# A change to a kernel

A Trainium2 kernel in Tile for eight cores. Each change is traced through the code before it is run; then its result is given, and at the end why.

## The inputs

From the reference program:

~~~python
kernel_name = 'mk_decoder_preln_d1_seqx_r4_095a4c'
~~~

The reference program's inputs, by name, type and shape, before any split over the cores:

~~~text
x: bfloat16 [4, 1024, 256]
ctx_1024: bfloat16 [4, 77, 256]
L0_attn_qkv_w: bfloat16 [768, 256]
L0_attn_qkv_b: bfloat16 [768]
L0_attn_out_w: bfloat16 [256, 256]
L0_attn_out_b: bfloat16 [256]
L0_xattn_Wq: bfloat16 [256, 256]
L0_xattn_bq: bfloat16 [256]
L0_xattn_Wk: bfloat16 [256, 256]
L0_xattn_bk: bfloat16 [256]
L0_xattn_Wv: bfloat16 [256, 256]
L0_xattn_bv: bfloat16 [256]
L0_xattn_Wo: bfloat16 [256, 256]
L0_xattn_bo: bfloat16 [256]
L0_ffn_W_router: bfloat16 [256, 8]
L0_ffn_b_router: bfloat16 [8]
L0_ffn_W1: bfloat16 [8, 256, 1024]
L0_ffn_b1: bfloat16 [8, 1024]
L0_ffn_W2: bfloat16 [8, 1024, 256]
L0_ffn_b2: bfloat16 [8, 256]
~~~

## The kernel

This version passes the check below.

~~~python
import ml_dtypes
import numpy as np
import concourse.bass as bass
from concourse import mybir
from concourse.kernels.custom_comms.mesh import tile_mesh_allgather_device
from contextlib import ExitStack
BF = mybir.dt.bfloat16
F32 = mybir.dt.float32
AF = mybir.ActivationFunctionType
OP = mybir.AluOpType
AX = mybir.AxisListType
D, H, DH = 256, 16, 16
S, SQ, CTX = 1024, 512, 77
NE, FF = 8, 1024
I32 = mybir.dt.int32
PSUM = bass.MemoryType.PSUM
CHUNKS = ((0, 256), (256, 256))
def input_shard_spec():
    return {
        "x": (("core_a", "core_b"), None, None),
        "ctx_1024": (("core_a", "core_b"), None, None),
    }
def _tables():
    il = np.arange(128)
    q = np.zeros((128, SQ))
    kown = np.zeros((128, SQ))
    koth = np.zeros((2, 128, SQ))
    for j in range(4):
        for qb in range(4):
            sl = slice(128 * qb, 128 * qb + 128)
            q[32 * j + 16 + qb, sl] = 1
            q[32 * j + 20 + qb, sl] = 1
            q[32 * j + 24 + qb, sl] = il
            for lb in range(4):
                kl = slice(128 * lb, 128 * lb + 128)
                for tab, dist in ((kown, lb - qb), (koth[0], lb + 4 - qb), (koth[1], lb - 4 - qb)):
                    s = np.sign(dist)
                    tab[32 * j + 16 + qb, kl] = -4 * 128 * abs(dist)
                    tab[32 * j + 20 + qb, kl] = -4 * s * il
                    tab[32 * j + 24 + qb, kl] = 4 * s
        kown[32 * j + 28 : 32 * j + 30] = 1
        koth[:, 32 * j + 28 : 32 * j + 30] = 1
    slope = np.zeros((128, 4))
    for t in range(4):
        for j in range(4):
            slope[32 * j + 16 : 32 * j + 28, t] = 0.5 ** (4 * t + j)
            slope[32 * j + 28 : 32 * j + 32, t] = 1
    dist = np.abs(il[:, None] - il[None, :]).astype(np.float32)
    selb = np.zeros((128, 128))
    for j in range(4):
        selb[32 * j + 16, 32 * j : 32 * j + 32] = 1
    return q, kown, koth, slope, dist, selb
def kernel(tc, ins, outs):
    nc = tc.nc
    ins = {k: v[:] for k, v in ins.items()}
    out = outs[0][:].rearrange("b s d -> (b s) d")
    bf = lambda a: np.ascontiguousarray(a).astype(ml_dtypes.bfloat16)
    tq, tko, tkx, tslope, tdist, tselb = _tables()
    c_id = nc.inline_tensor(bf(np.eye(128)), name="c_id")
    c_q = nc.inline_tensor(bf(tq), name="c_q")
    c_ko = nc.inline_tensor(bf(tko), name="c_ko")
    c_kx = nc.inline_tensor(bf(tkx), name="c_kx")
    c_sl = nc.inline_tensor(tslope.astype(np.float32), name="c_sl")
    c_selb = nc.inline_tensor(bf(tselb), name="c_selb")
    def nosync(a, b):
        tc.add_manual_dep(a.ins, b.ins.name, mybir.DependencyInfo(mybir.DependencyClass.NoSync, mybir.DependencyReason.DATA), reason="order")
    def sync(a, b):
        tc.add_manual_dep(a.ins, b.ins.name, mybir.DependencyInfo(mybir.DependencyClass.Sync, mybir.DependencyReason.DATA), reason="order")
    with ExitStack() as es:
        cst = es.enter_context(tc.tile_pool(name="cst", bufs=1))
        wk = es.enter_context(tc.tile_pool(name="wk", bufs=2))
        pp = es.enter_context(tc.tile_pool(name="pp", bufs=8))
        ps2 = es.enter_context(tc.tile_pool(name="ps2", bufs=3, space=PSUM))
        ps1 = es.enter_context(tc.tile_pool(name="ps1", bufs=1, space=PSUM))
        def C(shape, dt, name):
            return cst.tile(shape, dt, name=name)
        def big(shape, dt, name):
            return ps2.tile(shape, dt, name=name, tag="sp")
        def pt(shape, dt, name):
            return ps1.tile(shape, dt, name=name, tag="ps1")
        def order(insts):
            for a, b in zip(insts, insts[1:]):
                nosync(b, a)
        xt = C([128, 8, D], BF, "xt")
        wqkv = C([128, 6, D], BF, "wqkv")
        ident = C([128, 128], BF, "ident")
        qtab = C([128, SQ], BF, "qtab")
        ktab = C([128, 2, SQ], BF, "ktab")
        slope = C([128, 4], F32, "slope")
        x = ins["x"]
        half = nc.sync.snap(nc.sync.partition_id() % 2)
        order([
            nc.sync.dma_start(xt[:, 0:4, :], x[0, bass.ds(half * 512, 512), :].rearrange("(t p) d -> p t d", p=128)),
            nc.sync.dma_start(xt[:, 4:8, :], x[0, bass.ds((1 - half) * 512, 512), :].rearrange("(t p) d -> p t d", p=128)),
            nc.sync.dma_start(ktab[:, 1, :], c_kx[bass.ds(half, 1)].rearrange("o p s -> p (o s)")),
        ])
        order([
            nc.scalar.dma_start(ident[:], c_id[:]),
            nc.scalar.dma_start(wqkv[:], ins["L0_attn_qkv_w"].rearrange("(i p) d -> p i d", p=128)),
            nc.scalar.dma_start(qtab[:], c_q[:]),
            nc.scalar.dma_start(ktab[:, 0, :], c_ko[:]),
        ])
        rq = C([128, 128], BF, "rq")
        nc.vector.memset(rq[0:32, :], 0.0)
        qb = ins["L0_attn_qkv_b"].rearrange("(t j w e) -> t j w e", t=4, j=4, w=3)
        disti = C([128, 128], I32, "disti")
        dist = C([128, 128], F32, "dist")
        order([
            nc.gpsimd.iota(disti[:], [[1, 128]], base=0, channel_multiplier=-1),
            nc.gpsimd.dma_start(rq[0:4, :].rearrange("t (j e) -> t j e", j=4)[:, :, 0:16], qb[:, :, 0, :]),
            nc.gpsimd.dma_start(slope[:], c_sl[:]),
            nc.gpsimd.dma_start(rq[4:8, :].rearrange("t (j e) -> t j e", j=4)[:, :, 0:16], qb[:, :, 2, :]),
        ])
        di = nc.vector.scalar_tensor_tensor(dist[:], disti[:], -1.0, disti[:], OP.mult, OP.max)
        wqT = C([128, 2, H, 32], BF, "wqT")
        wkT = C([128, 2, H, 32], BF, "wkT")
        wvT = C([128, 2, H, DH], BF, "wvT")
        vaug = C([128, 8, H, 32], BF, "vaug")
        nc.gpsimd.memset(wqT[:, :, :, 16:32], 0.0)
        nc.gpsimd.memset(wkT[:, :, :, 16:32], 0.0)
        nc.gpsimd.memset(vaug[:, :, :, 16:32], 1.0)
        def rsqrt(mv, n, tag):
            v = wk.tile([128, n], F32, name=tag + "v", tag="rs_v")
            y = wk.tile([128, n], F32, name=tag + "y", tag="rs_y")
            a = wk.tile([128, n], F32, name=tag + "a", tag="rs_a")
            u = wk.tile([128, n], F32, name=tag + "u", tag="rs_u")
            nc.vector.tensor_scalar(v[:], mv[:, :, 1], 1e-5, None, OP.add)
            nc.vector.tensor_scalar(y[:].bitcast(I32), v[:].bitcast(I32), -0.5, 1597463007.0, OP.mult, OP.add)
            nc.vector.tensor_scalar(a[:], v[:], -0.5, None, OP.mult)
            for _ in range(2):
                nc.vector.tensor_tensor(u[:], y[:], y[:], OP.mult)
                nc.vector.tensor_tensor(u[:], u[:], a[:], OP.mult)
                nc.vector.scalar_tensor_tensor(y[:], u[:], 1.5, y[:], OP.add, OP.mult)
            return y
        def layernorm(src, n, name, ps, norm, evac, dstT):
            st = wk.tile([128, n, 6], F32, name=name + "_st", tag="ln_st")
            mv = wk.tile([128, n, 2], F32, name=name + "_mv", tag="ln_mv")
            for i in range(n):
                nc.vector.bn_stats(st[:, i, :], src(i))
            for i in range(n):
                nc.vector.bn_aggr(mv[:, i, :], st[:, i, :])
            rs = rsqrt(mv, n, name)
            if "s" in norm:
                nb = wk.tile([128, n], F32, name=name + "_nb", tag="ln_nb")
                nc.vector.scalar_tensor_tensor(nb[:], mv[:, :, 0], -1.0, rs[:], OP.mult, OP.mult)
            xn = wk.tile([128, n, D], BF, name=name + "_xn", tag="ln_xn")
            p = ps([128, 2, n * 128], BF, name + "_T")
            for i in range(n):
                if norm[i] == "v":
                    nc.vector.tensor_scalar(xn[:, i, :], src(i), mv[:, i, 0:1], rs[:, i : i + 1], OP.subtract, OP.mult)
                else:
                    nc.scalar.activation(xn[:, i, :], src(i), AF.Identity, bias=nb[:, i : i + 1], scale=rs[:, i : i + 1])
                for c in range(2):
                    nc.tensor.transpose(p[:, c, 128 * i : 128 * i + 128], xn[:, i, 128 * c : 128 * c + 128], ident[:])
            w = n * 128 // len(evac)
            for j, e in enumerate(evac):
                (nc.vector.tensor_copy if e == "v" else nc.scalar.copy)(dstT[:, :, w * j : w * j + w], p[:, :, w * j : w * j + w])
            return xn
        ex = C([128, H, 128], BF, "ex")
        def ex_heads(t):
            for h in range(4 * t, 4 * t + 4):
                nc.scalar.activation(ex[:, h, :], dist[:], AF.Exp, scale=-(0.5**h))
        ex_heads(0)
        for c in range(2):
            p = big([128, 6 * 128], BF, "wT")
            for i in range(6):
                nc.tensor.transpose(p[:, 128 * i : 128 * i + 128], wqkv[:, i, 128 * c : 128 * c + 128], ident[:])
            pv = p[:].rearrange("p (h w e) -> p h w e", h=H, w=3)
            nc.scalar.copy(wqT[:, c, :, 0:16], pv[:, :, 0, :])
            nc.scalar.copy(wkT[:, c, :, 0:16], pv[:, :, 1, :])
            nc.scalar.copy(wvT[:, c], pv[:, :, 2, :])
        qcol = C([128, 4], F32, "qcol")
        vcolb = C([128, 4], BF, "vcolb")
        p = pt([128, 32], BF, "rqT")
        nc.tensor.transpose(p[:], rq[0:32, :], ident[0:32, 0:32])
        nc.scalar.copy(qcol[:], p[:, 0:4])
        nc.scalar.copy(vcolb[:], p[:, 4:8])
        qT = C([128, 4, SQ], BF, "qT")
        kT = C([128, 4, 2, 512], BF, "kT")
        xnT = C([128, 2, S], BF, "xnT")
        def prep_q(t, lo=0, n=512, ps=None):
            p = (ps or pt)([128, n], F32, "qp")
            for c in range(2):
                nc.tensor.matmul(p[:], wqT[:, c, 4 * t : 4 * t + 4, :].rearrange("p h e -> p (h e)"), xnT[:, c, lo : lo + n], start=c == 0, stop=c == 1)
            nc.vector.scalar_tensor_tensor(qT[:, t, lo : lo + n], p[:], qcol[:, t : t + 1], qtab[:, lo : lo + n], OP.add, OP.add)
        def prep_k(t, hf, lo=0, n=512, ps=None):
            p = (ps or pt)([128, n], F32, "kp")
            for c in range(2):
                nc.tensor.matmul(p[:], wkT[:, c, 4 * t : 4 * t + 4, :].rearrange("p h e -> p (h e)"), xnT[:, c, 512 * hf + lo : 512 * hf + lo + n], start=c == 0, stop=c == 1)
            nc.vector.scalar_tensor_tensor(kT[:, t, hf, lo : lo + n], ktab[:, hf, lo : lo + n], slope[:, t : t + 1], p[:], OP.mult, OP.add)
        def prep_v(kb, ps=None, cp=None):
            p = (ps or pt)([128, 2, 256], F32, "vp")
            for i in range(2):
                for c in range(2):
                    nc.tensor.matmul(p[:, i, :], xnT[:, c, 128 * (kb + i) : 128 * (kb + i) + 128], wvT[:, c].rearrange("p h e -> p (h e)"), start=c == 0, stop=c == 1)
            (cp or nc.vector.tensor_copy)(vaug[:, kb : kb + 2, :, 0:16], p[:].rearrange("p i (h e) -> p i h e", h=H))
        layernorm(lambda i: xt[:, i, :], 4, "ln1a", big, "vvss", "vs", xnT[:, :, 0:512])
        prep_q(0, 0, 256, big)
        prep_k(0, 0, 0, 256, big)
        prep_k(0, 0, 256, 256, big)
        prep_v(0, big, nc.scalar.copy)
        prep_v(2, pt, nc.scalar.copy)
        layernorm(lambda i: xt[:, 4 + i, :], 4, "ln1b", pt, "ssss", "sv", xnT[:, :, 512:1024])
        warm = C([128, 512], BF, "warm")
        nc.vector.memset(warm[:], 1.0)
        wps = ps1.tile([128, 512], F32, name="wps", tag="acc")
        for _ in range(16):
            nc.tensor.matmul(wps[:], warm[:, 0:128], warm[:], start=True, stop=True)
        rows = C([128, 128], BF, "rows")
        nc.vector.memset(rows[:], 0.0)
        selb = C([128, 128], BF, "selb")
        outb1 = C([1, D], BF, "outb1")
        brb = C([128, NE], BF, "brb")
        bo1 = C([1, D], BF, "bo1")
        woutr = C([128, 2, D], BF, "woutr")
        xw = {n: C([128, 2, D], BF, "x" + n) for n in ("Wq", "Wk", "Wv", "Wo")}
        ctxr = C([CTX, D], BF, "ctxr")
        wrt = C([128, 2, NE], BF, "wrt")
        b2t = C([NE, D], BF, "b2t")
        ones1 = C([1, 128], BF, "ones1")
        nc.gpsimd.memset(ones1[:], 1.0)
        w1 = C([128, NE, 2, FF], BF, "w1")
        w2 = C([128, NE, 8, D], BF, "w2")
        def late_loads(after):
            ld = [
                (selb[:], c_selb[:]),
                (woutr[:], ins["L0_attn_out_w"].rearrange("(c p) d -> p c d", p=128)),
                (xw["Wo"][:], ins["L0_xattn_Wo"].rearrange("(c p) d -> p c d", p=128)),
                (ctxr[:], ins["ctx_1024"][0]),
                (xw["Wk"][:], ins["L0_xattn_Wk"].rearrange("(c p) d -> p c d", p=128)),
                (xw["Wq"][:], ins["L0_xattn_Wq"].rearrange("(c p) d -> p c d", p=128)),
                (xw["Wv"][:], ins["L0_xattn_Wv"].rearrange("(c p) d -> p c d", p=128)),
                (rows[0:64, :], ins["L0_ffn_b1"].rearrange("e (c f) -> (e c) f", f=128)),
            ]
            ld += [(rows[64 + 2 * i : 66 + 2 * i, :], ins["L0_xattn_" + n].rearrange("(c f) -> c f", f=128)) for i, n in enumerate(("bq", "bk", "bv"))]
            ld += [
                (outb1[:], ins["L0_attn_out_b"].partition_broadcast(1)),
                (bo1[:], ins["L0_xattn_bo"].partition_broadcast(1)),
                (brb[:], ins["L0_ffn_b_router"].partition_broadcast(128)),
                (wrt[:], ins["L0_ffn_W_router"].rearrange("(c p) e -> p c e", p=128)),
                (b2t[:], ins["L0_ffn_b2"]),
            ]
            for e in range(NE):
                ld.append((w1[:, e], ins["L0_ffn_W1"][e].rearrange("(c p) f -> p c f", p=128)))
                ld.append((w2[:, e], ins["L0_ffn_W2"][e].rearrange("(c p) d -> p c d", p=128)))
            prev = None
            for d, s in ld:
                a = nc.sync.dma_start(d, s)
                sync(a, after)
                if prev is not None:
                    nosync(a, prev)
                prev = a
        woT = C([128, 4, 2, 128], BF, "woT")
        xWoT = C([128, 2, D], BF, "xWoT")
        gT = C([128, 2, CTX], BF, "gT")
        kbr = C([1, CTX], BF, "kbr")
        vo = C([CTX, D], BF, "vo")
        outr = C([1, D], BF, "outr")
        cols = C([128, 72], F32, "cols")
        colsb = C([128, 72], BF, "colsb")
        b1c = lambda e, f: cols[:, e * 8 + f : e * 8 + f + 1]
        bqc = lambda c: colsb[:, 64 + c : 65 + c]
        bkc = lambda c: colsb[:, 66 + c : 67 + c]
        bvc = lambda c: colsb[:, 68 + c : 69 + c]
        def late_weights():
            wop = C([128, 2, 4, 4, 32], BF, "wop")
            nc.gpsimd.memset(wop[:], 0.0)
            for c in range(2):
                nc.gpsimd.tensor_copy(wop[:, c, :, :, 0:16], woutr[:, c, :].rearrange("p (t j e) -> p t j e", t=4, j=4))
            for t in range(4):
                p = pt([128, 256], BF, "wT2")
                for i in range(2):
                    nc.tensor.transpose(p[:, 128 * i : 128 * i + 128], wop[:, i, t].rearrange("p j e -> p (j e)"), ident[:])
                nc.vector.tensor_copy(woT[:, t].rearrange("p c o -> p (c o)"), p[:])
                yield
            p = pt([1, D], F32, "obp")
            for t in range(4):
                nc.tensor.matmul(p[:], vcolb[:, t : t + 1], woT[:, t].rearrange("p c o -> p (c o)"), start=t == 0, stop=t == 3)
            nc.vector.tensor_tensor(outr[:], p[:], outb1[:], OP.add)
            yield
            p = pt([128, 128], BF, "rowsT")
            nc.tensor.transpose(p[:], rows[:], ident[:])
            nc.vector.tensor_copy(cols[:], p[:, 0:72])
            nc.vector.tensor_copy(colsb[:], p[:, 0:72])
            yield
            p = pt([128, 2, 256], BF, "wT2")
            for c in range(2):
                for i in range(2):
                    nc.tensor.transpose(p[:, c, 128 * i : 128 * i + 128], xw["Wo"][:, i, 128 * c : 128 * c + 128], ident[:])
            nc.vector.tensor_copy(xWoT[:], p[:])
            yield
            ctxT = C([128, 2, CTX], BF, "ctxT")
            p = pt([128, 2, CTX + 1], BF, "ctxp")
            for c in range(2):
                nc.tensor.transpose(p[:, c, 0:CTX], ctxr[:, 128 * c : 128 * c + 128], ident[0:CTX, 0:CTX])
            nc.vector.tensor_copy(ctxT[:], p[:, :, 0:CTX])
            yield
            mT = C([128, 2, D], BF, "mT")
            nT = C([128, 2, D], BF, "nT")
            uvec = C([128, 2], BF, "uvec")
            wvec = C([128, 2], F32, "wvec")
            for lw, rw, dst in ((xw["Wk"], xw["Wq"], mT), (xw["Wv"], xWoT, nT)):
                p = pt([128, 2, D], F32, "mp")
                for a in range(2):
                    for c in range(2):
                        nc.tensor.matmul(p[:, a, :], lw[:, c, 128 * a : 128 * a + 128], rw[:, c, :], start=c == 0, stop=c == 1)
                nc.vector.tensor_copy(dst[:], p[:])
                yield
            p = pt([128, 4], F32, "up")
            for a in range(2):
                for c in range(2):
                    nc.tensor.matmul(p[:, a : a + 1], xw["Wk"][:, c, 128 * a : 128 * a + 128], bqc(c), start=c == 0, stop=c == 1)
            for a in range(2):
                for c in range(2):
                    nc.tensor.matmul(p[:, 2 + a : 3 + a], xw["Wq"][:, c, 128 * a : 128 * a + 128], bkc(c), start=c == 0, stop=c == 1)
            nc.vector.tensor_copy(uvec[:], p[:, 0:2])
            nc.vector.tensor_copy(wvec[:], p[:, 2:4])
            yield
            p = pt([128, 2, CTX], F32, "gp")
            for a in range(2):
                for c in range(2):
                    nc.tensor.matmul(p[:, a, :], mT[:, c, 128 * a : 128 * a + 128], ctxT[:, c, :], start=c == 0, stop=c == 1)
            for a in range(2):
                nc.vector.tensor_scalar(gT[:, a, :], p[:, a, :], wvec[:, a : a + 1], None, OP.add)
            yield
            p = pt([1, CTX], F32, "kbp")
            for c in range(2):
                nc.tensor.matmul(p[:], uvec[:, c : c + 1], ctxT[:, c, :], start=c == 0, stop=c == 1)
            nc.vector.tensor_copy(kbr[:], p[:])
            yield
            c2 = C([1, D], BF, "c2")
            p = pt([1, D], F32, "c2p")
            for c in range(2):
                nc.tensor.matmul(p[:], bvc(c), xWoT[:, c, :], start=c == 0, stop=c == 1)
            nc.vector.tensor_tensor(c2[:], p[:], bo1[:], OP.add)
            yield
            p = pt([CTX, D], F32, "vop")
            for c in range(2):
                nc.tensor.matmul(p[:], ctxT[:, c, :], nT[:, c, :], start=c == 0, stop=False)
            nc.tensor.matmul(p[:], ones1[:, 0:CTX], c2[:], start=False, stop=True)
            nc.vector.tensor_copy(vo[:], p[:])
            yield
        attT = C([128, 4, SQ], BF, "attT")
        chain = [None]
        def pe_block(insts):
            if chain[0] is not None:
                nosync(insts[0], chain[0])
            chain[0] = insts[-1]
        def attention(q0, Q, hooks):
            nk = 512 // Q
            nb = 8 // nk
            batches = [(t, b) for t in range(4) for b in range(nb)]
            live = {}
            accs = {}
            def scores(n):
                t, b = batches[n]
                sps = [big([128, 2, nk, Q], F32, "sp") for _ in range(2)]
                mm = []
                for kk in range(nk):
                    kb = b * nk + kk
                    for j in range(4):
                        r = 32 * j
                        mm.append(nc.tensor.matmul(sps[j // 2][:, j % 2, kk, :], kT[r : r + 32, t, kb // 4, 128 * (kb % 4) : 128 * (kb % 4) + 128], qT[r : r + 32, t, q0 : q0 + Q], start=True, stop=True, skip_group_check=True))
                pe_block(mm)
                live[n] = sps
            def exps(n):
                t, b = batches[n]
                out = []
                for pr, sp in enumerate(live[n]):
                    pe = pp.tile([128, 2, nk, Q], BF, name="pe")
                    a = nc.scalar.activation(pe[:], sp[:], AF.Exp, scale=0.25)
                    for kk in range(nk):
                        kb = b * nk + kk
                        o = 128 * kb - q0
                        if 0 <= o < Q:
                            h0 = 4 * t + 2 * pr
                            nc.gpsimd.tensor_tensor(pe[:, :, kk, o : o + 128], pe[:, :, kk, o : o + 128], ex[:, h0 : h0 + 2, :], OP.mult)
                    out.append(pe)
                live[n] = out
                return a
            def pv(n):
                t, b = batches[n]
                if b == 0:
                    accs[t] = ps1.tile([128, Q], F32, name="acc", tag="acc")
                acc = accs[t]
                pes = live.pop(n)
                mm = []
                for kk in range(nk):
                    kb = b * nk + kk
                    for j in range(4):
                        mm.append(nc.tensor.matmul(acc[32 * j : 32 * j + 32, :], vaug[:, kb, 4 * t + j, :], pes[j // 2][:, j % 2, kk, :], start=kb == 0, stop=kb == 7, skip_group_check=True))
                pe_block(mm)
                if b == nb - 1:
                    finish(t)
            def finish(t):
                acc = accs.pop(t)
                oraw = wk.tile([128, Q], BF, name="oraw")
                nc.vector.tensor_copy(oraw[:], acc[:])
                lb = pt([128, Q], F32, "lb")
                nc.tensor.matmul(lb[:], selb[:], oraw[:], start=True, stop=True)
                rl = wk.tile([128, Q], F32, name="rl")
                nc.vector.tensor_scalar(rl[:], lb[:], 1e-30, 0.0, OP.subtract, OP.max)
                nc.vector.reciprocal(rl[:], rl[:])
                nc.vector.tensor_tensor(attT[:, t, q0 : q0 + Q], oraw[:], rl[:], OP.mult)
            scores(0)
            for n in range(len(batches)):
                if n + 1 < len(batches):
                    scores(n + 1)
                a = exps(n)
                if n >= 1:
                    pv(n - 1)
                for f in hooks.get(n, ()):
                    f(a)
            pv(len(batches) - 1)
        res = C([128, 4, D], F32, "res")
        wm = C([128, 4, NE], F32, "wm")
        xn3T = C([128, 2, SQ], BF, "xn3T")
        def middle(q0, Q, ps):
            tts = range(q0 // 128, (q0 + Q) // 128)
            nt = len(tts)
            for tt in tts:
                p = ps([128, 256], F32, "op")
                for t in range(4):
                    nc.tensor.matmul(p[:], attT[:, t, 128 * tt : 128 * tt + 128], woT[:, t].rearrange("p c o -> p (c o)"), start=t == 0, stop=False)
                nc.tensor.matmul(p[:], ones1[:], outr[:], start=False, stop=True)
                nc.vector.tensor_tensor(res[:, tt, :], p[:], xt[:, tt, :], OP.add)
                yield
            xn2T = wk.tile([128, 2, Q], BF, name="xn2T")
            layernorm(lambda i: res[:, tts[i], :], nt, "ln2", ps, "vv", "v", xn2T[:])
            yield
            for i, tt in enumerate(tts):
                tsl = slice(128 * i, 128 * i + 128)
                p = ps([128, CTX], F32, "xs")
                for c in range(2):
                    nc.tensor.matmul(p[:], xn2T[:, c, tsl], gT[:, c, :], start=c == 0, stop=False)
                nc.tensor.matmul(p[:], ones1[:, 0:128], kbr[:], start=False, stop=True)
                nm = wk.tile([128, 1], F32, name="nm")
                nc.vector.tensor_reduce(nm[:], p[:], AX.X, OP.max)
                nc.vector.tensor_scalar(nm[:], nm[:], -1.0 / 16, None, OP.mult)
                px = wk.tile([128, CTX], BF, name="px")
                ls = wk.tile([128, 1], F32, name="ls")
                nc.scalar.activation(px[:], p[:], AF.Exp, bias=nm[:], scale=1.0 / 16, accum_out=ls[:])
                nc.vector.reciprocal(ls[:], ls[:])
                nc.vector.tensor_scalar(px[:], px[:], ls[:], None, OP.mult)
                p = ps([CTX, 128], BF, "pxT")
                nc.tensor.transpose(p[:], px[:], ident[:])
                pxT = wk.tile([CTX, 128], BF, name="pxTs")
                nc.vector.tensor_copy(pxT[:], p[:])
                p = ps([128, D], F32, "xo")
                for c in range(2):
                    nc.tensor.matmul(p[:], xn2T[:, c, tsl], xWoT[:, c, :], start=c == 0, stop=False)
                nc.tensor.matmul(p[:], pxT[:], vo[:], start=False, stop=True)
                nc.vector.tensor_tensor(res[:, tt, :], p[:], res[:, tt, :], OP.add)
                yield
            layernorm(lambda i: res[:, tts[i], :], nt, "ln3", ps, "vv", "v", xn3T[:, :, q0 : q0 + Q])
            yield
            wmb = wk.tile([128, nt, NE], BF, name="wmb")
            wmT = wk.tile([NE, nt, 128], BF, name="wmT")
            for i, tt in enumerate(tts):
                p = ps([128, NE], F32, "lg")
                for c in range(2):
                    nc.tensor.matmul(p[:], xn3T[:, c, 128 * tt : 128 * tt + 128], wrt[:, c, :], start=c == 0, stop=c == 1)
                lg = wk.tile([128, NE], F32, name="lgs")
                nc.vector.tensor_tensor(lg[:], p[:], brb[:], OP.add)
                m8 = wk.tile([128, 8], F32, name="m8")
                nc.vector.max(m8[:], lg[:])
                nm = wk.tile([128, 1], F32, name="nm2")
                nc.vector.tensor_scalar(nm[:], m8[:, 0:1], -1.0, None, OP.mult)
                ee = wk.tile([128, NE], F32, name="ee")
                nc.scalar.activation(ee[:], lg[:], AF.Exp, bias=nm[:])
                s2 = wk.tile([128, 1], F32, name="s2")
                nc.vector.scalar_tensor_tensor(wm[:, tt, :], lg[:], m8[:, 1:2], ee[:], OP.is_ge, OP.mult, accum_out=s2[:])
                nc.vector.reciprocal(s2[:], s2[:])
                nc.vector.tensor_scalar(wm[:, tt, :], wm[:, tt, :], s2[:], None, OP.mult)
                nc.vector.tensor_copy(wmb[:, i, :], wm[:, tt, :])
                p = ps([NE, 128], BF, "wmp")
                nc.tensor.transpose(p[:], wmb[:, i, :], ident[:])
                nc.vector.tensor_copy(wmT[:, i, :], p[:])
                p = ps([128, D], F32, "b2p")
                nc.tensor.matmul(p[:], wmT[:, i, :], b2t[:], start=True, stop=True)
                nc.vector.tensor_tensor(res[:, tt, :], p[:], res[:, tt, :], OP.add)
                yield
        def experts(q0, Q, ps):
            tts = range(q0 // 128, (q0 + Q) // 128)
            g = 512 // Q
            for e in range(NE):
                hT = wk.tile([128, 8, Q], BF, name="hT")
                for f0 in range(0, 8, 2):
                    p = ps([128, 2, Q], F32, "hp")
                    for i in range(2):
                        for c in range(2):
                            nc.tensor.matmul(p[:, i, :], w1[:, e, c, 128 * (f0 + i) : 128 * (f0 + i) + 128], xn3T[:, c, q0 : q0 + Q], start=c == 0, stop=c == 1)
                    for i in range(2):
                        f = f0 + i
                        if i and ps is not pt:
                            nc.scalar.activation(hT[:, f, :], p[:, i, :], AF.Relu, bias=b1c(e, f))
                        else:
                            nc.vector.tensor_scalar(hT[:, f, :], p[:, i, :], b1c(e, f), 0.0, OP.add, OP.max)
                    yield
                for i, tt in enumerate(tts):
                    p = ps([128, D], F32, "yp")
                    for f in range(8):
                        nc.tensor.matmul(p[:], hT[:, f, 128 * i : 128 * i + 128], w2[:, e, f, :], start=f == 0, stop=f == 7)
                    nc.vector.scalar_tensor_tensor(res[:, tt, :], p[:], wm[:, tt, e : e + 1], res[:, tt, :], OP.mult, OP.add)
                    yield
        def gather(q0, Q, k):
            nt = Q // 128
            mine = C([128, nt * D], BF, "mine%d" % k)
            every = C([128, 8, nt * D], BF, "every%d" % k)
            nc.vector.tensor_copy(mine[:], res[:, q0 // 128 : q0 // 128 + nt, :].rearrange("p t d -> p (t d)"))
            tile_mesh_allgather_device(tc, every[:], mine[:], "R p f -> S p R f", replica_groups=[list(range(8))])
            o = out.rearrange("(r t p) d -> p r t d", r=8, p=128)
            for r in range(8):
                eng = (nc.sync, nc.scalar)[r % 2]
                eng.dma_start(o[:, r, q0 // 128 : q0 // 128 + nt, :], every[:, r, :].rearrange("p (t d) -> p t d", t=nt))
        hooks = {
            0: [lambda a: late_loads(a), lambda a: prep_k(0, 1), lambda a: prep_v(4)],
            1: [lambda a: prep_v(6), lambda a: prep_q(0, 256, 256)],
            2: [lambda a: prep_q(1), lambda a: prep_k(1, 0), lambda a: ex_heads(1)],
            3: [lambda a: prep_k(1, 1)],
            5: [lambda a: prep_q(2), lambda a: prep_k(2, 0)],
            6: [lambda a: prep_k(2, 1), lambda a: ex_heads(2)],
            8: [lambda a: prep_q(3)],
            9: [lambda a: prep_k(3, 0)],
            10: [lambda a: prep_k(3, 1), lambda a: ex_heads(3)],
        }
        def pull(g, n):
            for _ in range(n):
                if next(g, "end") == "end":
                    return False
            return True
        lw = late_weights()
        for n in range(10, 16):
            hooks.setdefault(n, []).append(lambda a: pull(lw, 3))
        def chain_a():
            yield from middle(*CHUNKS[0], pt)
            yield from experts(*CHUNKS[0], pt)
        ga = chain_a()
        attention(*CHUNKS[0], hooks)
        pull(lw, 99)
        attention(*CHUNKS[1], {n: [lambda a: pull(ga, 2)] for n in range(1, 16)})
        gb = middle(*CHUNKS[1], big)
        more = True
        while pull(gb, 1):
            more = pull(ga, 3)
        pull(ga, 999)
        gather(*CHUNKS[0], 0)
        pull(experts(*CHUNKS[1], big), 999)
        gather(*CHUNKS[1], 1)
~~~

## The check

Each version is built for the chip and then run in the instruction-level simulator with its race detector on. The run must end, and the outputs must be finite and agree with the reference within bounds. A version can fail by a data race, a semaphore race, a deadlock, NaN or inf, wrong values, a read of memory that it has not written, or a refusal by the build. The simulator fills memory that was never written with NaN and refuses most reads of bytes that still belong to an earlier tile. Tile gives a tile its slot at its first write; tiles of one tag take their slots in the order in which the code first writes them, while other ready work may be reordered; a deadlock over slots is found when the kernel is built.

## Change 1, to the kernel above

~~~diff
--- before.py
+++ after.py
@@ -119,6 +119,7 @@
         nc.gpsimd.memset(wqT[:, :, :, 16:32], 0.0)
         nc.gpsimd.memset(wkT[:, :, :, 16:32], 0.0)
         nc.gpsimd.memset(vaug[:, :, :, 16:32], 1.0)
+        rs_marks = []
         def rsqrt(mv, n, tag):
             v = wk.tile([128, n], F32, name=tag + "v", tag="rs_v")
             y = wk.tile([128, n], F32, name=tag + "y", tag="rs_y")
@@ -128,15 +129,17 @@
             nc.vector.tensor_scalar(y[:].bitcast(I32), v[:].bitcast(I32), -0.5, 1597463007.0, OP.mult, OP.add)
             nc.vector.tensor_scalar(a[:], v[:], -0.5, None, OP.mult)
             for _ in range(2):
-                nc.vector.tensor_tensor(u[:], y[:], y[:], OP.mult)
+                rs_marks.append(nc.vector.tensor_tensor(u[:], y[:], y[:], OP.mult))
                 nc.vector.tensor_tensor(u[:], u[:], a[:], OP.mult)
                 nc.vector.scalar_tensor_tensor(y[:], u[:], 1.5, y[:], OP.add, OP.mult)
             return y
-        def layernorm(src, n, name, ps, norm, evac, dstT):
+        def layernorm(src, n, name, ps, norm, evac, dstT, after=None, first=None):
             st = wk.tile([128, n, 6], F32, name=name + "_st", tag="ln_st")
             mv = wk.tile([128, n, 2], F32, name=name + "_mv", tag="ln_mv")
             for i in range(n):
-                nc.vector.bn_stats(st[:, i, :], src(i))
+                a = nc.vector.bn_stats(st[:, i, :], src(i))
+                if after is not None:
+                    nosync(a, after)
             for i in range(n):
                 nc.vector.bn_aggr(mv[:, i, :], st[:, i, :])
             rs = rsqrt(mv, n, name)
@@ -144,18 +147,21 @@
                 nb = wk.tile([128, n], F32, name=name + "_nb", tag="ln_nb")
                 nc.vector.scalar_tensor_tensor(nb[:], mv[:, :, 0], -1.0, rs[:], OP.mult, OP.mult)
             xn = wk.tile([128, n, D], BF, name=name + "_xn", tag="ln_xn")
-            p = ps([128, 2, n * 128], BF, name + "_T")
-            for i in range(n):
-                if norm[i] == "v":
-                    nc.vector.tensor_scalar(xn[:, i, :], src(i), mv[:, i, 0:1], rs[:, i : i + 1], OP.subtract, OP.mult)
-                else:
-                    nc.scalar.activation(xn[:, i, :], src(i), AF.Identity, bias=nb[:, i : i + 1], scale=rs[:, i : i + 1])
-                for c in range(2):
-                    nc.tensor.transpose(p[:, c, 128 * i : 128 * i + 128], xn[:, i, 128 * c : 128 * c + 128], ident[:])
-            w = n * 128 // len(evac)
+            last = None
             for j, e in enumerate(evac):
-                (nc.vector.tensor_copy if e == "v" else nc.scalar.copy)(dstT[:, :, w * j : w * j + w], p[:, :, w * j : w * j + w])
-            return xn
+                p = ps([128, 2, 256], BF, name + "_T")
+                for k in range(2):
+                    i = 2 * j + k
+                    if norm[i] == "v":
+                        last = nc.vector.tensor_scalar(xn[:, i, :], src(i), mv[:, i, 0:1], rs[:, i : i + 1], OP.subtract, OP.mult)
+                    else:
+                        nc.scalar.activation(xn[:, i, :], src(i), AF.Identity, bias=nb[:, i : i + 1], scale=rs[:, i : i + 1])
+                    for c in range(2):
+                        t = nc.tensor.transpose(p[:, c, 128 * k : 128 * k + 128], xn[:, i, 128 * c : 128 * c + 128], ident[:])
+                        if first is not None:
+                            nosync(t, first)
+                (nc.vector.tensor_copy if e == "v" else nc.scalar.copy)(dstT[:, :, 256 * j : 256 * j + 256], p[:])
+            return xn, last
         ex = C([128, H, 128], BF, "ex")
         def ex_heads(t):
             for h in range(4 * t, 4 * t + 4):
@@ -172,7 +178,7 @@
         qcol = C([128, 4], F32, "qcol")
         vcolb = C([128, 4], BF, "vcolb")
         p = pt([128, 32], BF, "rqT")
-        nc.tensor.transpose(p[:], rq[0:32, :], ident[0:32, 0:32])
+        rqt = nc.tensor.transpose(p[:], rq[0:32, :], ident[0:32, 0:32])
         nc.scalar.copy(qcol[:], p[:, 0:4])
         nc.scalar.copy(vcolb[:], p[:, 4:8])
         qT = C([128, 4, SQ], BF, "qT")
@@ -194,18 +200,24 @@
                 for c in range(2):
                     nc.tensor.matmul(p[:, i, :], xnT[:, c, 128 * (kb + i) : 128 * (kb + i) + 128], wvT[:, c].rearrange("p h e -> p (h e)"), start=c == 0, stop=c == 1)
             (cp or nc.vector.tensor_copy)(vaug[:, kb : kb + 2, :, 0:16], p[:].rearrange("p i (h e) -> p i h e", h=H))
-        layernorm(lambda i: xt[:, i, :], 4, "ln1a", big, "vvss", "vs", xnT[:, :, 0:512])
-        prep_q(0, 0, 256, big)
+        _, ln_a = layernorm(lambda i: xt[:, i, :], 4, "ln1a", big, "vvsv", "vs", xnT[:, :, 0:512], after=di, first=rqt)
+        prep_q(0, 0, 256, pt)
         prep_k(0, 0, 0, 256, big)
         prep_k(0, 0, 256, 256, big)
-        prep_v(0, big, nc.scalar.copy)
-        prep_v(2, pt, nc.scalar.copy)
-        layernorm(lambda i: xt[:, 4 + i, :], 4, "ln1b", pt, "ssss", "sv", xnT[:, :, 512:1024])
+        def warm_up(n, after):
+            for k in range(n):
+                m = nc.tensor.matmul(wps[:], warm[:, 0:128], warm[:], start=True, stop=True)
+                if k == 0 and after is not None:
+                    sync(m, after)
         warm = C([128, 512], BF, "warm")
         nc.vector.memset(warm[:], 1.0)
         wps = ps1.tile([128, 512], F32, name="wps", tag="acc")
-        for _ in range(16):
-            nc.tensor.matmul(wps[:], warm[:, 0:128], warm[:], start=True, stop=True)
+        warm_up(14, None)
+        for i, a in enumerate(rs_marks):
+            warm_up(4, a)
+        warm_up(2, ln_a)
+        def ln_other():
+            layernorm(lambda i: xt[:, 4 + i, :], 4, "ln1b", pt, "svsv", "sv", xnT[:, :, 512:1024], after=ln_a)
         rows = C([128, 128], BF, "rows")
         nc.vector.memset(rows[:], 0.0)
         selb = C([128, 128], BF, "selb")
@@ -400,8 +412,7 @@
                 nc.tensor.matmul(lb[:], selb[:], oraw[:], start=True, stop=True)
                 rl = wk.tile([128, Q], F32, name="rl")
                 nc.vector.tensor_scalar(rl[:], lb[:], 1e-30, 0.0, OP.subtract, OP.max)
-                nc.vector.reciprocal(rl[:], rl[:])
-                nc.vector.tensor_tensor(attT[:, t, q0 : q0 + Q], oraw[:], rl[:], OP.mult)
+                nc.gpsimd.tensor_tensor(attT[:, t, q0 : q0 + Q], oraw[:], rl[:], OP.divide)
             scores(0)
             for n in range(len(batches)):
                 if n + 1 < len(batches):
@@ -514,8 +525,8 @@
                 eng = (nc.sync, nc.scalar)[r % 2]
                 eng.dma_start(o[:, r, q0 // 128 : q0 // 128 + nt, :], every[:, r, :].rearrange("p (t d) -> p t d", t=nt))
         hooks = {
-            0: [lambda a: late_loads(a), lambda a: prep_k(0, 1), lambda a: prep_v(4)],
-            1: [lambda a: prep_v(6), lambda a: prep_q(0, 256, 256)],
+            0: [lambda a: late_loads(a), lambda a: prep_v(0), lambda a: prep_v(2), lambda a: ln_other(), lambda a: prep_k(0, 1)],
+            1: [lambda a: prep_v(4), lambda a: prep_v(6), lambda a: prep_q(0, 256, 256)],
             2: [lambda a: prep_q(1), lambda a: prep_k(1, 0), lambda a: ex_heads(1)],
             3: [lambda a: prep_k(1, 1)],
             5: [lambda a: prep_q(2), lambda a: prep_k(2, 0)],
~~~

### Trace

1. Inventory, in diff order.
- `rs_marks = []`, with the first multiply of each Newton trip in `rsqrt` appended.
- `layernorm` gains `after` and `first`: NoSync edges on `bn_stats` and on the transposes.
- The single PSUM tile `[128, 2, n*128]` becomes one `[128, 2, 256]` BF tile per `evac` letter; the return becomes `(xn, last)`.
- `rqt` names the bias transpose.
- ln1a uses "vvsv"; `prep_q(0, 0, 256, pt)` moves to tag `ps1`.
- `prep_v(0)`, `prep_v(2)` and ln1b move to hook 0, and `prep_v(4)` to hook 1.
- `warm_up` issues matmuls into `wps` (tag `acc`), some after Sync edges.
- `finish` drops the reciprocal and multiply for `nc.gpsimd.tensor_tensor(..., OP.divide)`.

2. Do the new layernorm indices cover all tiles? For n=4 and two letters, j=0 gives i=0,1 and columns 0..255; j=1 gives i=2,3 and columns 256..511. For ln2 and ln3, n=2 and `"v"` give i=0,1 and the whole 256 columns of `xn2T` or of the `xn3T` slice. Each tile receives four transposes: c in 0,1 times k in 0,1, at columns 0 and 128. `p[:]` is therefore wholly written before its copy. A tile takes 2*256*2 = 1024 bytes, inside one bank. Callers in `middle` ignore the returned tuple; the ln1a caller unpacks it.

3. Are the transposes sound in PSUM? Each writes 128 contiguous bf16 elements from an even offset. The Trainium skill's PSUM page states that such transposes write aligned word pairs and never accumulate, clearing bits only; no accumulation group shares the bank, because two live tiles do not share one. Nothing is lost.

4. Is `last` valid? In "vvsv" i=3 is a Vector op, so `ln_a` is the i=3 normalise, not None. In "svsv" the "s" entries at i=0 and 2 read `nb`, which is created because `"s" in norm`. "vvsv" also creates it for i=2.

5. Which way do the edges point? `nosync(a, b)` puts a behind b, as `nosync(b, a)` inside `order` shows. `bn_stats` of ln1a goes behind `di`, which needs only the iota. The ln1a transposes go behind `rqt`, which needs `rq` and `ident`. The `rq` bytes come from a memset and two DMAs that do not depend on layernorm. The ln1b `bn_stats` goes behind `ln_a`, earlier in the code. All these edges lie within one engine (Vector or Tensor) and run backward in code order, so no cycle appears.

6. Can the warm matmuls wait for ever? At `for i, a in enumerate(rs_marks)` only ln1a has run `rsqrt`, so the list has two members. The matmuls are 14 + 4 + 4 + 2 = 24, all into `wps`, 2048 bytes and one bank. The Sync edges wait for Vector multiplies and `ln_a`, none of which waits for those matmuls. `warm` is memset to 1.0 before use. `wps` and `warm` are closure names bound before the first call of `warm_up`. Nothing reads `wps`; its slot is freed after the last matmul, and the first `acc` write in `pv(0)` follows.

7. Does slot order on `ps1` close a cycle? First writes run: `rqT`, `qp`, then in hook 0 `vp`, `vp`, ln1b_T j=0, ln1b_T j=1, `kp`; hook 1: `vp`, `vp`, `qp`. With `bufs=1`, ln1b_T j=1 is first written after the copy of j=0, which is coded inside the same j trip. Every one of these tiles has its reader coded before the next tile's first write. On `sp` the order is wT, wT, ln1a_T, ln1a_T, kp, kp, then pairs of scores tiles. With three slots, ln1a_T j=1 takes the slot of the first wT, freed by three scalar copies. The second pair of scores needs a slot freed by `exps(0)`, which depends only on scores(0). The PSUM total stays 3*2 + 1 + 1 = 8 banks.

8. Does each moved producer precede its reader? Chunk 0 has Q=256, nk=2, nb=4. scores(0) reads kT blocks 0,1 and scores(1) blocks 2,3, both written before `attention`. Hook 0 writes vaug blocks 0..3, then xnT 512..1023, then kT half 1. In trip n=1 scores(2) reads kT blocks 4,5, written by then, and `pv(0)` reads vaug 0,1. Hook 1 writes vaug 4..7 from the xnT half finished in hook 0. In n=2 `pv(1)` reads vaug 2,3; n=3 reads 4,5; n=4 reads 6,7. `prep_q(0, 256, 256)` feeds only chunk 1. The last trip, batch 15, reads t=3 data prepared in hooks 8 to 10, unchanged.

9. Could `pe_block` deadlock with the moved work? pv(0) is placed behind scores(2), which needs `prep_k(0, 1)` and thus ln1b. Those need `xt` loads, Vector and Scalar work and the `ps1` slot, never pv(0). The first `lb` tile comes in `finish(0)` at n=4, later in `ps1` order.

10. Is the divide legal and correct? `oraw` is bf16 SBUF, `rl` is F32 SBUF, `attT` is bf16 SBUF; the PSUM operand `lb` is consumed by Vector first, so the Trainium skill's PSUM rule that GpSimd cannot touch PSUM is kept. Shapes are `[128, 256]` on all three. The operand order gives oraw / rl, equal to the old product with a reciprocal. The denominator is row 32j+16 of `oraw`, a sum of positive exponentials against the 1.0 columns of vaug, broadcast by `selb` to all 32 rows. It is positive, as the old reciprocal also needed. Whether the builder accepts `divide` on this engine the Trainium skill does not say; this remains open as a build risk.

11. Does the removed pair lose a wait? `rl` and `oraw` have two slots each, and their reader is now the GpSimd instruction. Tile tracks that access, so the next write of a slot waits for it, and the `attT` readers in `middle` wait for the GpSimd write. Same-engine neighbours, the `pe` multiplies, touch other tiles. The shared port only causes blocking.

12. Late loads: `late_loads(a)` is still first in hook 0, before any `selb` or `xw` reader, and the `rows` memset still comes earlier in the code. SBUF growth is nil.

13. Weighing: no race, unwritten read or cycle emerges. The riskiest new access is the GpSimd divide; its operands are all SBUF with matched shapes and a positive denominator, and only its acceptance by the build is unproven. The moved `prep_v` and ln1b work is closed by hooks 0 and 1 preceding `pv(0)` and scores(2). The forecast is a pass.

Verdict before the run: it passes the check (chance of passing: 80 in 100).

### Result

The version was refused by the build.

~~~text
AssertionError: tensor_tensor on nc.gpsimd: divide with in0 dt.bfloat16, in1 dt.float32 and out dt.bfloat16 has no Pool-engine datapath: with a floating-point out the Pool engine runs only pow, or add, subtract and mult on floating-point inputs (neuron-cc: NCC_IBIR766 "the Pool engine only supports pow/add/subtract/mult for float TensorTensor", or NCC_IXCG966 / NCC_IXCG083 when in0 is a 32- or 64-bit integer); use nc.vector.tensor_tensor
~~~

## Trying a fix

The build refuses the new last line of `finish`, `nc.gpsimd.tensor_tensor(attT[:, t, q0 : q0 + Q], oraw[:], rl[:], OP.divide)`. In the message, in0 bfloat16 is `oraw`, in1 float32 is `rl` and out bfloat16 is `attT`; with such an output the Pool engine runs only pow, or add, subtract and mult on floating-point inputs. Steps 10 and 13 left this acceptance open and still forecast a pass. The repair has to supply the same quotient without a Pool divide. The removed Vector reciprocal of `rl` supplies 1/rl, and a Pool mult by `oraw` completes it. Moving the divide to Vector would abandon the move of this last operation to GpSimd. This is the only `OP.divide` in the printed kernel, so no other place needs mending.

~~~diff
--- before.py
+++ after.py
@@ -413,5 +413,6 @@
                 rl = wk.tile([128, Q], F32, name="rl")
                 nc.vector.tensor_scalar(rl[:], lb[:], 1e-30, 0.0, OP.subtract, OP.max)
-                nc.gpsimd.tensor_tensor(attT[:, t, q0 : q0 + Q], oraw[:], rl[:], OP.divide)
+                nc.vector.reciprocal(rl[:], rl[:])
+                nc.gpsimd.tensor_tensor(attT[:, t, q0 : q0 + Q], oraw[:], rl[:], OP.mult)
             scores(0)
             for n in range(len(batches)):
~~~

Mult on floating-point inputs is in the list that the message allows, and the arithmetic is again that of the passing kernel. The operands stay in SBUF, and Tile makes the Pool read of `rl` wait for the Vector reciprocal. No tile or slot is added. What remains is a second fault that the refusal hid, in the warm matmuls' Sync edges or in the work moved to hook 0; the traced orders show no cycle there, so a pass is likely. Chance of passing: 87 in 100.

The patched version passed the check.

The pass confirms the cause: with the Pool divide gone, the build accepts the version and nothing else in the change fails (the patched version was not run on a chip). The patch cures the fault for the check, without added order edges. It gives up part of the offload, since the Vector engine again runs the reciprocal and GpSimd keeps the multiply. No other printed place needs mending.

## Why change 1 failed

The deciding rule comes from the message: a `tensor_tensor` on the Pool engine is built only where that engine has a datapath for the operation together with its dtypes. Before the change, the division in `finish` was a Vector reciprocal and a Vector multiply, so GpSimd was never asked for it. The assertion falls when the instruction is built, in `finish(0)` of the first `attention` call; order, slots and values play no part.

On a chip. The build refuses this version, so no program exists and nothing reaches a chip.

The trace in hindsight. Step 10 went wrong. It asked whether the divide is legal, checked memory space, shapes, operand order and a positive denominator, and then left acceptance by the build open. Step 13 named the same instruction as the riskiest access and still forecast a pass. An unproven acceptance was weighed as a small risk, although everything else checked about the operands could not settle it. Step 13 also says that hooks 0 and 1 precede `pv(0)` and scores(2). Only hook 0 does: in trip n=1 hook 1 is coded after both. That slip is harmless, since `pv(2)`, in trip n=3, is the first reader of the `vaug` blocks 4 to 7 that hook 1 writes.

The printed lines showed a contrast: the one `nc.gpsimd.tensor_tensor` in the kernel before the change, in `exps`, uses `OP.mult`. That does not prove a refusal, but it left the new operation without precedent on that engine.

The patched version keeps the layernorm, hook and warm-up changes, the `rs_marks` edges included, and passed. This bears out the trace's finding that those parts bring no fault.

To carry over. When elementwise work moves from the Vector engine to GpSimd, check the operation together with the input and output dtypes as well as the memory: with a floating-point output, the message allows a GpSimd `tensor_tensor` only pow, or add, subtract and mult on floating-point inputs, so a divide is refused.
